# A change to a kernel

A Trainium2 kernel in raw Bass for eight cores. Each change is traced through the code before it is run; then its result is given, and at the end why.

## The inputs

From the reference program:

~~~python
kernel_name = 'mk_prb_d1_jaxref_2048_6486e7'
def setup_inputs(seed: int = 0):
    np.random.seed(seed)
    _w = jnp.asarray
    def _L0_attn_setup():
        import jax, jax.numpy as jnp
        import numpy as np
        D_MODEL = 2048
        NUM_HEADS = 16
        NUM_GROUPS = 4
        HEAD_DIM = D_MODEL // NUM_HEADS
        ROPE_THETA = 10000.0
        def apply_rope(x):
            B, S, H, Dh = x.shape
            inv_freq = 1.0 / ROPE_THETA ** (jnp.arange(0, Dh, 2, dtype=jnp.float32) / Dh)
            pos = jnp.arange(S, dtype=jnp.float32)
            ang = pos[:, None] * inv_freq[None, :]
            cos = jnp.cos(ang)[None, :, None, :]
            sin = jnp.sin(ang)[None, :, None, :]
            x1 = x[..., 0::2]
            x2 = x[..., 1::2]
            r1 = x1 * cos - x2 * sin
            r2 = x1 * sin + x2 * cos
            return jnp.stack([r1, r2], axis=-1).reshape(B, S, H, Dh)
        key = jax.random.key(seed)
        kx, kq, kk, kv, ko = jax.random.split(key, 5)
        B, S = (4, 4096)
        x = jax.random.normal(kx, (B, S, D_MODEL), dtype=jnp.float32)
        init = 0.02
        Wq = jax.random.normal(kq, (D_MODEL, D_MODEL), dtype=jnp.float32) * init
        Wk = jax.random.normal(kk, (D_MODEL, D_MODEL), dtype=jnp.float32) * init
        Wv = jax.random.normal(kv, (D_MODEL, D_MODEL), dtype=jnp.float32) * init
        Wo = jax.random.normal(ko, (D_MODEL, D_MODEL), dtype=jnp.float32) * init
        return {'x': x, 'Wq': Wq, 'Wk': Wk, 'Wv': Wv, 'Wo': Wo}
    _L0_attn_in = _L0_attn_setup()
    def _L0_ffn_setup():
        import jax, jax.numpy as jnp
        import numpy as np
        DIM = 2048
        HID = 5632
        ZERO_POINT = 128.0
        def _qlinear(x, wq, scale):
            W = (wq.astype(jnp.float32) - ZERO_POINT) * scale[:, None]
            return jnp.einsum('bsd,hd->bsh', x, W)
        key = jax.random.key(seed)
        ks = jax.random.split(key, 7)
        B, S = (4, 2048)
        sg = jax.random.uniform(ks[1], (HID,)) * (0.02 / np.sqrt(DIM)) + 0.0001
        su = jax.random.uniform(ks[3], (HID,)) * (0.02 / np.sqrt(DIM)) + 0.0001
        sd = jax.random.uniform(ks[5], (DIM,)) * (0.02 / np.sqrt(HID)) + 0.0001
        return {'x': jax.random.normal(ks[0], (B, S, DIM), dtype=jnp.float32), 'wq_gate': jax.random.randint(ks[2], (HID, DIM), 0, 256, dtype=jnp.int32), 's_gate': sg, 'wq_up': jax.random.randint(ks[4], (HID, DIM), 0, 256, dtype=jnp.int32), 's_up': su, 'wq_down': jax.random.randint(ks[6], (DIM, HID), 0, 256, dtype=jnp.int32), 's_down': sd}
    _L0_ffn_in = _L0_ffn_setup()
    _d = {
        "L0_attn_x": _L0_attn_in["x"],
        "L0_attn_Wq": _L0_attn_in["Wq"],
        "L0_attn_Wk": _L0_attn_in["Wk"],
        "L0_attn_Wv": _L0_attn_in["Wv"],
        "L0_attn_Wo": _L0_attn_in["Wo"],
        "L0_ffn_wq_gate": _L0_ffn_in["wq_gate"],
        "L0_ffn_s_gate": _L0_ffn_in["s_gate"],
        "L0_ffn_wq_up": _L0_ffn_in["wq_up"],
        "L0_ffn_s_up": _L0_ffn_in["s_up"],
        "L0_ffn_wq_down": _L0_ffn_in["wq_down"],
        "L0_ffn_s_down": _L0_ffn_in["s_down"],
    }
    _x0 = _d["L0_attn_x"]
    _d["L0_attn_x"] = jax.random.normal(jax.random.fold_in(jax.random.key(seed), 1), (2, 8192, 2048), dtype=_x0.dtype)
    del _x0
    return _d
~~~

## The kernel

This version passes the check below. Parts that the changes do not touch are left out, as marked.

~~~python
import numpy as np
import contextlib
import ml_dtypes
import concourse.bass as bass
import concourse.mybir as mybir
from concourse.bass_utils import run_bass_kernel_spmd
F32 = mybir.dt.float32
BF16 = mybir.dt.bfloat16
U8 = mybir.dt.uint8
AF = mybir.ActivationFunctionType
ALU = mybir.AluOpType
AX = mybir.AxisListType
D = 2048
HID = 5632
NH = 16
T = 2048
CH = 1024
NCH = 2
# ... lines 19 to 24 left out
KB = 1024
GP = (10, 12)
GOFF = (0, 10)
NG = len(GP)
X1A, X2B, DAB, S1, SA, SB, S2 = range(7)
# ... lines 30 to 44 left out
        un = Unit(kind, c, len(units), n[kind], nj)
# ... lines 46 to 67 left out
def build_program():
    nc = bass.Bass("TRN2", target_bir_lowering=False)
    dx = nc.dram_tensor("x", [T, D], F32, kind="ExternalInput").ap()
    dwq = nc.dram_tensor("wq", [8, 128, 4096], BF16, kind="ExternalInput").ap()
    dwk = nc.dram_tensor("wk", [8, 128, 4096], BF16, kind="ExternalInput").ap()
    dwv = nc.dram_tensor("wv", [8, 128, 4096], BF16, kind="ExternalInput").ap()
    dwo = nc.dram_tensor("wo", [8, 128, 4096], BF16, kind="ExternalInput").ap()
    dwg = nc.dram_tensor("wg", [22, 128, 4096], U8, kind="ExternalInput").ap()
    dwu = nc.dram_tensor("wu", [22, 128, 4096], U8, kind="ExternalInput").ap()
    dwd = nc.dram_tensor("wd", [8, 128, 11264], U8, kind="ExternalInput").ap()
    dsg = nc.dram_tensor("sg", [44, 128], F32, kind="ExternalInput").ap()
    dsu = nc.dram_tensor("su", [44, 128], F32, kind="ExternalInput").ap()
    dsd = nc.dram_tensor("sd", [16, 128], F32, kind="ExternalInput").ap()
    deye = nc.dram_tensor("eye", [128, 128], F32, kind="ExternalInput").ap()
    dmska = nc.dram_tensor("mska", [9, 128], BF16, kind="ExternalInput").ap()
# ... lines 83 to 88 stand in the diff
        k = names[name] = names.get(name, 0) + 1
        return nc.alloc_sbuf_tensor_at(f"{name}_{k}", shape, dt, offset=BASE + o)
    X7 = at("X7", [128, 7 * 4096], BF16, 0)
    Qb = at("Qb", [128, 16384], BF16, 56 * KB)
    Vb = at("Vb", [128, 16384], BF16, 88 * KB)
# ... lines 94 to 100 stand in the diff
    act7 = at("act7", [128, 7 * 12 * 512], BF16, 116 * KB)
    VTS = at("vT_s", [128, 3 * 528], BF16, 194 * KB)
    ON = [at("o_n", [128, 512], BF16, 198 * KB + 1024 * k) for k in range(3)]
    RAW = {
        "qkv": [at("raw", [128, 4096], BF16, o * KB) for o in (152, 160)],
        "ef": [at("raw", [128, 6144], BF16, o * KB) for o in (56, 68)],
    }
    DF = {
        "qkv": [at("wdf", [128, 5120], BF16, o * KB) for o in (174, 184)],
        "first": [at("wdf", [128, 5120], BF16, 182 * KB)],
        "ef": [at("wdf", [128, 7680], BF16, o * KB) for o in (80, 95)],
    }
    SNAP = {
        "qkv": [at("snap", [128, 512], F32, (168 + 2 * k) * KB) for k in range(3)],
        "ef": [at("snap", [128, 512], F32, (110 + 2 * k) * KB) for k in range(3)],
    }
    STW = [at("stw", [128, 2048], F32, o * KB) for o in (176, 184)]
    TMP = at("acttmp", [128, 1024], BF16, 200 * KB)
    G = at("gate", [128, 2048], BF16, 105 * KB)
    ST = {
        "fa": [at("st", [128, 2048], F32, o * KB) for o in (186, 194)],
# ... lines 122 to 128 stand in the diff
        nonlocal m
        m = (m + 63) // 64 * 64
        t = at(name, shape, dt, m)
        m += nbytes
        return t
    eye_f = ata("eye_f", [128, 128], F32, 512)
    eye_b = ata("eye_b", [128, 128], BF16, 256)
# ... lines 136 to 142 left out
    eps_t = ata("eps_t", [128, 1], F32, 16)
    bn6 = ata("bn6", [128, 96], F32, 384)
    mv2 = ata("mv2", [128, 8], F32, 32)
    stdt = ata("stdt", [128, 4], F32, 16)
    rstd = ata("rstd", [128, 4], F32, 16)
    nmr = ata("nmr", [128, 4], F32, 16)
    ri4 = ata("ri4", [128, 12], F32, 48)
    assert BASE + m <= 229376 - 512, f"sbuf over budget: {BASE + m}"
    pq = nc.alloc_psum_tensor("pq", [128, 2048], F32)
    p3 = pq[:, 1536:2048]
    pb4 = nc.alloc_psum_tensor("pb4", [128, 1024], BF16)
    pb5 = nc.alloc_psum_tensor("pb5", [128, 1024], BF16)
    pb6 = nc.alloc_psum_tensor("pb6", [128, 1024], BF16)
    pb7 = nc.alloc_psum_tensor("pb7", [128, 1024], BF16)
    BA = [pq[:, 0:512], pb4[:].bitcast(F32)]
    BB = [pq[:, 512:1024], pb5[:].bitcast(F32)]
# ... lines 159 to 165 stand in the diff
    stx = contextlib.ExitStack()
    def sem(name):
        return stx.enter_context(nc.semaphore(name))
# ... lines 169 to 173 left out
    s_r8 = [sem(f"s_r8{k}") for k in range(2)]
    s_do = [sem(f"s_do{k}") for k in range(2)]
    s_acc = [sem(f"s_acc{k}") for k in range(2)]
# ... lines 177 to 182 stand in the diff
    a_std = sem("a_std")
    v_rc = sem("v_rc")
    v_nmr = sem("v_nmr")
    a_xn = sem("a_xn")
    p_tr = sem("p_tr")
    a_xnt = sem("a_xnt")
    v_xnt = sem("v_xnt")
    v_xs = sem("v_xs")
    p_scl = sem("p_scl")
    a_scl = sem("a_scl")
    p_prod = sem("p_prod")
    v_df = sem("v_df")
    a_ct = sem("a_ct")
    a_sn = sem("a_sn")
    v_c = sem("v_c")
# ... lines 198 to 203 left out
    v_f = sem("v_f")
    p_tp = sem("p_tp")
    v_y = sem("v_y")
# ... lines 207 to 218 left out
    DW = [dwq, dwk, dwv]
    UNITS = schedule()
    PER = len(UNITS) // NCH
    QKV0, WO0 = 0, 24
    EF0 = 32
    FZ0 = PER - 8
    TILES = (0, 4, 1, 5, 2, 6, 3, 7)
# ... lines 226 to 235 left out
    def view(t, off, dims):
        row = t[:].ap[0][0]
        return bass.AP(t, off, [[row, 128]] + dims)
    def operand(un, name, j):
        if un.kind in ("qkv", "gate", "up"):
# ... lines 241 to 260 left out
    def by8(ap):
        return ap.rearrange("p (g i) -> p g i", i=8)
    def issue_x(e, c, k, half):
# ... lines 264 to 271 stand in the diff
        def load_raw(un):
            u = un.u
            if un.kind == "qkv":
                if u - un.c * PER >= 2:
                    e.wait_ge(v_df, 2 * (u - 2) + 2)
                    e.wait_ge(p_prod, 7 * (u - 2) + 2)
                elif un.c > 0:
                    e.wait_ge(p_prod, 7 * PER * un.c)
                src = DW[un.mat][un.pr]
            else:
                if un.op == 0:
                    e.wait_ge(p_av, NBAT * un.c + 15)
                elif un.op == 1:
                    e.wait_ge(p_av, NBAT * un.c + 31)
                else:
                    e.wait_ge(v_df, 2 * (u - 2) + 2)
# ... lines 288 to 293 stand in the diff
                e.wait_ge(v_c, 6 * un.u + 6)
                e.dma_start(scr[un.c, un.op], STW[0][:]).then_inc(s_do[0], 16)
            else:
                e.wait_ge(a_we, 2 * un.i + 2)
                e.wait_ge(v_c, 6 * un.u + 6)
                e.dma_start(scr[un.c, un.op], STW[1][:]).then_inc(s_do[1], 16)
        def load_last(un):
# ... lines 301 to 304 left out
            if un.op >= 2:
                e.wait_ge(v_f, 4 * (un.i - 1))
            else:
                e.wait_ge(p_prod, 7 * (un.c * PER + FZ0))
            e.dma_start(ST["fz"][k][:], scr[un.c, un.op]).then_inc(s_scr[k], 16)
            if un.op >= 2:
                e.wait_ge(s_y[k], 32 * n)
            rows = dx[un.c * CH:(un.c + 1) * CH, :].rearrange("(h p) cc -> p h cc", p=128)
            e.dma_start(XR[k][:].rearrange("p (h cc) -> p h cc", h=8),
                        rows[:, :, un.op * 256:(un.op + 1) * 256]).then_inc(s_res[k], 16)
        def store_last(un):
            k = un.op % 2
            for h in range(2):
                e.wait_ge(v_y, 2 * un.i + h + 1)
                rows = dy[un.c * CH + h * 512:un.c * CH + (h + 1) * 512, :].rearrange("(j p) cc -> p j cc", p=128)
                e.dma_start(rows[:, :, un.op * 256:(un.op + 1) * 256],
# ... lines 321 to 343 stand in the diff
    def gpsimd_program(e):
        e.dma_start(eye_f[:], deye).then_inc(s_eye, 16)
        e.dma_start(scl_stage[0:44, 0:128], dsg).then_inc(s_scl, 16)
        e.dma_start(scl_stage[0:44, 128:256], dsu).then_inc(s_scl, 16)
        e.dma_start(scl_stage[0:16, 256:384], dsd).then_inc(s_scl, 16)
        e.dma_start(mkA[:], dmska).then_inc(s_msk, 16)
        e.dma_start(mkB[:], dmskb).then_inc(s_msk, 16)
        def load_raw(un):
            u = un.u
            e.wait_ge(v_df, 2 * (u - 2) + 2)
            e.wait_ge(p_prod, 7 * (u - 2) + 2)
            if un.kind == "gate":
                src = dwg[GOFF[un.g] + un.j]
            elif un.kind == "up":
                src = dwu[GOFF[un.g] + un.j]
            else:
                src = dwd[un.op][:, GOFF[un.g] * 512:(GOFF[un.g] + un.nj) * 512]
            e.dma_start(RAW["ef"][u % 2][:, 0:un.nj * 512], src).then_inc(s_r8[u % 2], 16)
# ... lines 362 to 368 left out
        for c in range(NCH):
            base = c * PER
# ... lines 371 to 377 left out
    def tensor_program(e):
# ... lines 379 to 391 left out
        def wait_c(w):
# ... lines 393 to 402 left out
            else:
                e.wait_ge(v_f, 4 * w.i + 2)
        def product(un, bank, weights, k, name, first, last):
            for j in range(un.nj):
                if un.kind in ("fa", "fz") and un.op == 0 and j == un.nj - 1 and name in (SB, SA, DAB):
                    e.wait_ge(v_as, 3 * (22 * un.c + GOFF[un.g] + GP[un.g] - 1) + 1 + (SB, SA, DAB).index(name))
                ins = e.matmul(bank[un.u % 2], weights(un, k, j), operand(un, name, j),
                               start=(first and j == 0), stop=(j == un.nj - 1), skip_group_check=True)
            ins.then_inc(p_prod, 1)
        def unit(un):
            u, s = un.u, un.u % 2
            k = u - un.c * PER
            w = UNITS[u - 2] if u >= 2 else None
# ... lines 416 to 422 stand in the diff
                e.wait_ge(a_vt, NBAT * (un.c + 1))
                e.wait_ge(v_at, 20 * un.c + 17)
            if un.kind in ("fa", "fz") and un.op == 0:
# ... lines 426 to 430 left out
            else:
                e.wait_ge(s_raw[s], 16 * loads(un))
# ... lines 433 to 438 stand in the diff
            if un.kind == "qkv" and un.mat == 2:
                scores(un.c, 4 * un.pr)
            if w is not None:
# ... lines 442 to 447 stand in the diff
            product(un, BA, diff, D1, DAB, True, True)
            e.wait_ge(a_sn, 3 * u + 1)
            e.wait_ge(v_df, 2 * u + 2)
            product(un, BB, diff, D5, X2B, False, True)
            if un.kind == "fz" and un.op > 0:
                transposes(UNITS[u - 1])
            if un.kind == "qkv" and un.mat == 2:
                scores(un.c, 4 * un.pr + 1)
            e.wait_ge(a_sn, 3 * u + 2)
            product(un, BC, diff, D2, X1A, False, True)
# ... lines 458 to 468 stand in the diff
        def scores(c, b):
            t = NBAT * c + b
            if b == 0:
                last = UNITS[c * PER + 15]
                e.wait_ge(a_qe, 2 * last.i + 2)
                e.wait_ge(v_c, 6 * last.u + 6)
# ... lines 475 to 482 left out
            e.matmul(pS, mkA[:], mkB[:], start=False, stop=True).then_inc(p_sc, 1)
        def transposes(un):
            s = un.u % 2
            ot = OT[un.op % 2]
            e.wait_ge(v_f, 4 * un.i + 4)
            for h, bank, tiles in ((0, BAh[s], (2, 1)), (1, pb7[:], (0, 3))):
                if h == 1:
                    e.wait_ge(v_y, 2 * un.i)
                for j in range(4):
                    for b in range(2):
                        o = tiles[b] * 512 + j * 128
                        ins = e.transpose(bank[:, j * 256 + b * 128:j * 256 + (b + 1) * 128], ot[:, o:o + 128], eye_b[:])
                ins.then_inc(p_tp, 1)
        e.wait_ge(v_const, 4)
        for c in range(NCH):
            for i in range(8):
                n = 8 * c + i
# ... lines 500 to 526 stand in the diff
            def product_v(b):
                t = NBAT * c + b
                e.wait_ge(a_vt, t + 1)
# ... lines 530 to 534 left out
                for j in range(4):
                    g = BLOCKS[b] * 4 + j
                    o = (b % 2) * 1024 + j * 256
                    ins = e.matmul(pq[:, o:o + 129], Qb[:, g * 128:(g + 1) * 128],
                                   VTS[:, b % 3 * 528 + j * 132:b % 3 * 528 + j * 132 + 129], start=True, stop=True)
                ins.then_inc(p_av, 1)
            def back(b):
# ... lines 542 to 545 left out
                for j in range(4):
                    ins = e.transpose(pOT[b % 2][:, j * 128:(j + 1) * 128], ON[b % 3][:, j * 128:(j + 1) * 128], eye_b[:])
# ... lines 548 to 550 left out
            e.wait_ge(v_c, 6 * last.u + 6)
            for b in range(NBAT):
# ... lines 553 to 555 left out
                for j in range(4):
                    g = BLOCKS[b] * 4 + j
                    ins = e.transpose(pVT[b % 2][:, j * 128:(j + 1) * 128], Vb[:, g * 128:(g + 1) * 128], eye_b[:])
                ins.then_inc(p_vt, 1)
# ... lines 560 to 562 left out
                    back(b - 2)
            product_v(NBAT - 1)
            back(NBAT - 2)
# ... lines 566 to 572 stand in the diff
            k = u - un.c * PER
            raw, df = RAW[stage(un)][u % 2], df_of(un)
            if un.ct >= 0:
                e.wait_ge(s_r8[u % 2], 16 * loads(un))
            else:
                e.wait_ge(s_raw[u % 2], 16 * loads(un))
            if k < 2:
                e.wait_ge(p_prod, 7 * PER * un.c)
            elif k == WO0:
                e.wait_ge(p_prod, 7 * u)
            elif k == WO0 + 1:
                e.wait_ge(p_vt, NBAT * (un.c + 1))
            elif k == WO0 + 2:
                e.wait_ge(p_av, NBAT * (un.c + 1))
            else:
                e.wait_ge(p_prod, 7 * (u - 2) + 7)
            e.tensor_tensor(view(df, 0, [[n, 3], [1, n]]), view(raw, 0, [[n, 3], [1, n]]),
                            view(raw, 3 * n, [[0, 3], [1, n]]), ALU.subtract).then_inc(v_df, 1)
            e.tensor_tensor(view(df, 3 * n, [[n, 2], [1, n]]), view(raw, n, [[n, 2], [1, n]]),
                            view(raw, 0, [[0, 2], [1, n]]), ALU.subtract).then_inc(v_df, 1)
        def unit(un):
            u, s, i = un.u, un.u % 2, un.i
            k = u - un.c * PER
# ... lines 596 to 601 stand in the diff
            e.wait_ge(v_c, 6 * u + 1)
            e.tensor_tensor(s1[:], s4[:], s1[:], ALU.add).then_inc(v_c, 1)
            if un.kind == "fz":
                e.wait_ge(s_scr[un.op % 2], 16 * (i // 2 + 1))
                ot, st = OT[un.op % 2], ST["fz"][un.op % 2]
                if un.op >= 2:
                    e.wait_ge(p_tp, 2 * (i - 1))
            e.wait_ge(p_prod, 7 * u + 4)
            e.wait_ge(v_c, 6 * u + 2)
            e.tensor_tensor(s4[:], s4[:], BB[s], ALU.subtract).then_inc(v_c, 1)
# ... lines 612 to 664 left out
            if un.kind == "up":
                e.wait_ge(v_c, 6 * u + 6)
                e.scalar_tensor_tensor(act(X2B, un.j), s1[:], suT[:, h1:h1 + 1], G[:, 1536:2048],
                                       ALU.mult, ALU.mult).then_inc(v_a, 1)
# ... lines 669 to 671 left out
                e.tensor_tensor(view(act7, o + SB * 512, [[512, 2], [1, 512]]), tmp,
                                view(act7, o + X2B * 512, [[0, 2], [1, 512]]), ALU.add).then_inc(v_as, 1)
                e.tensor_tensor(view(act7, o + S1 * 512, [[512, 2], [1, 512]]), tmp,
                                view(act7, o + X1A * 512, [[0, 2], [1, 512]]), ALU.add).then_inc(v_as, 1)
                e.tensor_tensor(act(DAB, un.j), act(X1A, un.j), act(X2B, un.j), ALU.subtract).then_inc(v_as, 1)
            if un.kind == "fz":
                e.wait_ge(v_c, 6 * u + 6)
                e.scalar_tensor_tensor(ot[:, 1536:2048], s1[:], sdT[:, o1:o1 + 1], st[:, 1536:2048],
                                       ALU.mult, ALU.add).then_inc(v_f, 1)
        def add_rows(un):
            s, k = un.u % 2, un.op % 2
            e.wait_ge(s_res[k], 16 * (un.i // 2 + 1))
            e.wait_ge(p_tp, 2 * un.i + 1)
# ... lines 685 to 690 stand in the diff
        for c in range(NCH):
            def stats(i):
                n = 8 * c + i
                sl = n % 4
                e.wait_ge(s_x[sl], 32 * (n // 4 + 1))
                if n >= 4:
                    e.wait_ge(a_xn, 2 * (n - 3))
                for j in range(4):
                    ins = e.bn_stats(bn6[:, 24 * sl + 6 * j:24 * sl + 6 * j + 6], xbuf[sl][:, 512 * j:512 * (j + 1)])
                ins.then_inc(v_bn, 1)
                e.wait_ge(v_bn, n + 1)
                e.bn_aggr(mv2[:, 2 * sl:2 * sl + 2], bn6[:, 24 * sl:24 * sl + 24]).then_inc(v_agg, 1)
                if n == 0:
                    e.wait_ge(s_eye, 16)
                    e.tensor_copy(eye_b[:], eye_f[:]).then_inc(v_const, 1)
                e.wait_ge(a_std, n + 1)
                e.reciprocal(rstd[:, sl:sl + 1], stdt[:, sl:sl + 1]).then_inc(v_rc, 1)
                e.wait_ge(v_rc, n + 1)
                e.tensor_scalar(nmr[:, sl:sl + 1], mv2[:, 2 * sl:2 * sl + 1], rstd[:, sl:sl + 1], -1.0,
                                ALU.mult, ALU.mult).then_inc(v_nmr, 1)
            def evict_xnt(i):
                n = 8 * c + i
# ... lines 713 to 750 stand in the diff
                b = attn[1][:].rearrange("p (h t) -> p h t", t=512)
                x1a, x2a, x1b, x2b = a[:, 0:8, t], a[:, 8:16, t], b[:, 0:8, t], b[:, 8:16, t]
                s1 = asum[S1][:].rearrange("p (h t) -> p h t", t=512)[:, :, t]
                sa = asum[SA][:].rearrange("p (h t) -> p h t", t=512)[:, :, t]
                dab = asum[DAB][:].rearrange("p (h t) -> p h t", t=512)[:, :, t]
                if n == 0:
                    e.wait_ge(a_at, NBAT * c + 8 * (q + 1))
                    e.tensor_tensor(s1, x1a, x1b, ALU.add).then_inc(v_at, 1)
                elif n == 1:
                    e.wait_ge(v_at, 20 * c + 5 * q + 1)
                    e.tensor_tensor(x1b, x1b, x2b, ALU.add).then_inc(v_at, 1)
                elif n == 2:
                    e.tensor_tensor(sa, x1a, x2a, ALU.add).then_inc(v_at, 1)
                elif n == 3:
                    e.tensor_tensor(dab, x1a, x2b, ALU.subtract).then_inc(v_at, 1)
# ... lines 766 to 770 left out
            for b in range(NBAT):
# ... lines 772 to 776 left out
                e.reciprocal(ri4[:, b % 3 * 4:b % 3 * 4 + 4].rearrange("p (g o) -> p g o", o=1),
                             pq[:, o:o + 1024].rearrange("p (g d) -> p g d", d=256)[:, :, 128:129]).then_inc(v_ri, 1)
# ... lines 779 to 781 left out
                e.tensor_tensor(ON[b % 3][:].rearrange("p (g d) -> p g d", d=128),
                                pq[:, o:o + 1024].rearrange("p (g d) -> p g d", d=256)[:, :, 0:128],
                                view(ri4, b % 3 * 4, [[1, 4], [0, 128]]), ALU.mult).then_inc(v_on, 1)
                if b >= 11 and (b - 11) % 8 < 5:
                    attn_sum((b - 11) // 8, (b - 11) % 8)
                if b == 26:
                    diffs(UNITS[c * PER + WO0])
            for n in range(5):
# ... lines 790 to 796 stand in the diff
            e.wait_ge(s_r8[u % 2], 16 * loads(un))
            e.wait_ge(v_df, 2 * u + 2)
            w = view(RAW["ef"][u % 2], 0, [[3 * n, 2], [1, n]])
            e.activation(w, w, AF.Identity, bias=zp_t[:]).then_inc(a_ct, 1)
        def wait_s4(w):
            if w.kind == "up":
                e.wait_ge(v_a, 4 * w.i + 3)
            elif w.kind == "fz":
                e.wait_ge(v_f, 4 * w.i + 3)
            elif w.kind == "gate":
# ... lines 807 to 809 left out
            else:
                e.wait_ge(v_c, 6 * w.u + 5)
        def wait_s1(w):
            if w.kind == "up":
                e.wait_ge(v_a, 4 * w.i + 4)
            elif w.kind == "fz":
                e.wait_ge(v_f, 4 * w.i + 4)
            elif w.kind == "gate":
                e.wait_ge(a_g, 4 * w.i + 4)
            elif w.kind == "fa":
                e.wait_ge(a_f, 4 * w.i + 4)
            else:
                e.wait_ge(v_c, 6 * w.u + 6)
        def unit(un):
            u, s, i = un.u, un.u % 2, un.i
            k = u - un.c * PER
# ... lines 826 to 831 stand in the diff
            e.activation(s3[:], BB[s], AF.Copy).then_inc(a_sn, 1)
            e.wait_ge(p_prod, 7 * u + 2)
            if w is not None:
                wait_s4(w)
            e.activation(s4[:], BC[s], AF.Copy).then_inc(a_sn, 1)
            if un.kind == "qkv" and un.mat == 2:
                exponentials(un.c, 4 * un.pr)
            e.wait_ge(p_prod, 7 * u + 3)
# ... lines 840 to 845 stand in the diff
                if un.mat == 2:
                    exponentials(un.c, 4 * un.pr + 1)
                e.wait_ge(v_c, 6 * u + 4)
                e.activation(qkv_dst(un, 1, 0), by8(BC[s]), AF.Copy).then_inc(a_qe, 1)
# ... lines 850 to 852 left out
            if un.kind == "wo":
# ... lines 854 to 856 left out
                e.wait_ge(v_c, 6 * u + 3)
                e.activation(st[:, 0:512], BB[s], AF.Copy).then_inc(a_we, 1)
                e.wait_ge(v_c, 6 * u + 4)
                e.activation(st[:, 512:1024], BC[s], AF.Copy).then_inc(a_we, 1)
# ... lines 861 to 876 left out
            if un.kind == "fa":
# ... lines 878 to 881 left out
                e.wait_ge(v_c, 6 * u + 3)
                e.activation(st[:, 0:512], BB[s], AF.Copy, scale=sdT[:, o0:o0 + 1]).then_inc(a_f, 1)
                e.wait_ge(v_c, 6 * u + 4)
                e.activation(st[:, 512:1024], BC[s], AF.Copy, scale=sdT[:, o1:o1 + 1]).then_inc(a_f, 1)
                if ahead is not None:
                    center(ahead)
                e.wait_ge(v_c, 6 * u + 5)
                e.activation(st[:, 1024:1536], s4[:], AF.Copy, scale=sdT[:, o0:o0 + 1]).then_inc(a_f, 1)
                e.wait_ge(v_c, 6 * u + 6)
                e.activation(st[:, 1536:2048], s1[:], AF.Copy, scale=sdT[:, o1:o1 + 1]).then_inc(a_f, 1)
        def exponentials(c, b):
            t = NBAT * c + b
# ... lines 894 to 935 stand in the diff
                t = NBAT * c + b
                e.wait_ge(p_ot, t + 1)
                half, at32 = BLOCKS[b] // 16, BLOCKS[b] % 16 * 4
                e.activation(attn[half][:].rearrange("p (h gg i) -> p h gg i", gg=64, i=8)[:, :, at32:at32 + 4, :],
                             pOT[b % 2][:, 0:512].rearrange("p (g h i) -> p h g i", g=4, i=8), AF.Copy).then_inc(a_at, 1)
            for b in range(NBAT):
# ... lines 942 to 945 left out
                e.activation(view(VTS, b % 3 * 528, [[132, 4], [1, 128]]),
                             pVT[b % 2][:, 0:512].rearrange("p (g d) -> p g d", d=128), AF.Copy).then_inc(a_vt, 1)
# ... lines 948 to 1009 left out
~~~

## The check

Each version is built for the chip and then run in the instruction-level simulator with its race detector on. The run must end, and the outputs must be finite and agree with the reference within bounds. A version can fail by a data race, a semaphore race, a deadlock, NaN or inf, wrong values, a read of memory that it has not written, or a refusal by the build. The simulator fills memory that was never written with NaN and refuses most reads of bytes that still belong to an earlier tile.

## Change 1, to the kernel above

~~~diff
--- before.py
+++ after.py
@@ -83,6 +83,7 @@
     dmskb = nc.dram_tensor("mskb", [9, 512], BF16, kind="ExternalInput").ap()
     dy = nc.dram_tensor("y", [T, D], F32, kind="ExternalOutput").ap()
     scr = nc.dram_tensor("scr", [NCH, 8, 128, 2048], F32).ap()
+    xns = nc.dram_tensor("xns", [8, 128, 2048], BF16).ap()
     BASE = 17408
     names = {}
     def at(name, shape, dt, o):
@@ -94,7 +95,10 @@
     Kb = at("Kb", [128, 16384], BF16, 120 * KB)
     xbuf = [at("xbuf", [128, 2048], F32, (56 + 8 * k) * KB) for k in range(4)]
     xn_b = [at("xn_b", [128, 2048], BF16, (88 + 4 * k) * KB) for k in range(4)]
-    TX = at("TX", [128, 8192], BF16, 104 * KB)
+    TX = [at("TX", [128, 8192], BF16, o * KB) for o in (104, 92)]
+    xpre = at("xpre", [128, 2048], F32, 194 * KB)
+    xpre_n = at("xpre_n", [128, 2048], BF16, 194 * KB)
+    xn_l = [at("xn_l", [128, 2048], BF16, o * KB) for o in (24, 28, 32, 36, 56, 60, 64, 80)]
     attn = [at("attn", [128, 8192], BF16, (120 + 16 * k) * KB) for k in range(2)]
     asum = {S1: at("asum", [128, 4096], BF16, 152 * KB), SA: at("asum", [128, 4096], BF16, 160 * KB),
             DAB: at("asum", [128, 4096], BF16, 168 * KB)}
@@ -122,7 +126,7 @@
         "fz": [at("st", [128, 2048], F32, o * KB) for o in (0, 8)],
     }
     OT = [at("outT", [128, 2048], BF16, o * KB) for o in (16, 20)]
-    XR = [at("xres", [128, 2048], F32, o * KB) for o in (24, 32)]
+    XR = [at("xres", [128, 2048], F32, o * KB) for o in (40, 48)]
     scl_stage = at("scl_stage", [44, 384], F32, 120 * KB)
     m = 202 * KB
     def ata(name, shape, dt, nbytes):
@@ -159,7 +163,7 @@
     BC = [pq[:, 1024:1536], pb6[:].bitcast(F32)]
     BF = [p3, p3]
     BAh = [pq[:, 0:512].bitcast(BF16), pb4[:]]
-    PBQ = [pb4, pb5, pb6, pb7]
+    PBQ = [pq[:, 512 * k:512 * (k + 1)].bitcast(BF16) for k in range(4)]
     pS = pb7[:].bitcast(F32)
     pVT = [pb4, pb5]
     pOT = [pb6, pb7]
@@ -177,6 +181,10 @@
     s_scr = [sem(f"s_scr{k}") for k in range(2)]
     s_res = [sem(f"s_res{k}") for k in range(2)]
     s_y = [sem(f"s_y{k}") for k in range(2)]
+    s_pre = sem("s_pre")
+    s_pst = sem("s_pst")
+    s_xl = [sem(f"s_xl{k}") for k in range(8)]
+    a_pn = sem("a_pn")
     v_const = sem("v_const")
     v_bn = sem("v_bn")
     v_agg = sem("v_agg")
@@ -264,8 +272,6 @@
         n = 8 * c + k
         if k >= 4:
             e.wait_ge(a_xn, 2 * (n - 3))
-        elif c > 0:
-            e.wait_ge(p_prod, 7 * PER * c)
         rows = c * CH + TILES[k] * 128 + 64 * half
         e.dma_start(xbuf[n % 4][64 * half:64 * half + 64, :], dx[rows:rows + 64, :]).then_inc(s_x[n % 4], 16)
     def sync_program(e):
@@ -288,6 +294,15 @@
                     e.wait_ge(p_prod, 7 * (u - 2) + 2)
                 src = dwo[un.op]
             e.dma_start(RAW[stage(un)][u % 2][:, 0:4096], src).then_inc(s_raw[u % 2], 16)
+        def load_ahead(i):
+            rows = CH + TILES[i] * 128
+            e.wait_ge(s_pst, 16 * i)
+            e.dma_start(xpre[:], dx[rows:rows + 128, :]).then_inc(s_pre, 16)
+        def store_ahead(i):
+            e.wait_ge(a_pn, i + 1)
+            e.dma_start(xns[i], xpre_n[:]).then_inc(s_pst, 16)
+        def load_rows(i):
+            e.dma_start(xn_l[i][:], xns[i]).then_inc(s_xl[i], 16)
         def store_partial(un):
             if un.op % 2 == 0:
                 e.wait_ge(a_we, 2 * un.i + 2)
@@ -321,23 +336,44 @@
                             XR[k][:, h * 1024:(h + 1) * 1024].rearrange("p (j cc) -> p j cc", j=4)).then_inc(s_y[k], 16)
         for c in range(NCH):
             base = c * PER
-            for k in range(8):
-                issue_x(e, c, k, 0)
-                if k == 3:
-                    load_raw(UNITS[base])
-                    load_raw(UNITS[base + 1])
+            if c == 0:
+                for k in range(8):
+                    issue_x(e, c, k, 0)
+                    if k == 3:
+                        load_raw(UNITS[base])
+                        load_raw(UNITS[base + 1])
+                load_ahead(0)
             for k in range(2, 24 + 2):
                 load_raw(UNITS[base + k])
+                if c == 0 and k % 2 == 1 and k < 18:
+                    store_ahead((k - 3) // 2)
+                if c == 0 and k % 2 == 0 and 4 <= k < 18:
+                    load_ahead((k - 2) // 2)
             for k in range(8):
                 if k + 2 < 8:
                     load_raw(UNITS[base + WO0 + k + 2])
                 store_partial(UNITS[base + WO0 + k])
             load_last(UNITS[base + FZ0])
             load_last(UNITS[base + FZ0 + 1])
+            if c + 1 < NCH:
+                e.wait_ge(s_pst, 16 * 8)
+                for i in range(4):
+                    load_rows(i)
             for k in range(8):
+                if c + 1 < NCH and k == 7:
+                    load_raw(UNITS[base + PER])
+                    load_raw(UNITS[base + PER + 1])
                 store_last(UNITS[base + FZ0 + k])
                 if k + 2 < 8:
                     load_last(UNITS[base + FZ0 + k + 2])
+                if c + 1 < NCH and k == 4:
+                    e.wait_ge(v_df, 2 * (base + FZ0 + 6) + 2)
+                    e.wait_ge(p_prod, 7 * (base + FZ0 + 6) + 2)
+                    for i in range(4, 7):
+                        load_rows(i)
+                if c + 1 < NCH and k == 5:
+                    e.wait_ge(p_prod, 7 * (base + FZ0 + 7))
+                    load_rows(7)
         for k in range(2):
             e.wait_ge(s_y[k], 32 * 4 * NCH)
         e.nop()
@@ -416,7 +452,7 @@
             if k == 0:
                 e.wait_ge(a_xnt, 8 * (un.c + 1))
                 e.wait_ge(v_xnt, 8 * (un.c + 1))
-                e.wait_ge(v_xs, 12 * (un.c + 1))
+                e.wait_ge(v_xs, 5 * un.c + 1)
             if k == WO0:
                 e.wait_ge(v_on, NBAT * (un.c + 1))
                 e.wait_ge(a_at, NBAT * (un.c + 1))
@@ -433,6 +469,8 @@
             product(un, BB, block, 0, SB, True, True)
             if w is not None:
                 wait_c(w)
+            if k == 0:
+                e.wait_ge(v_xs, 5 * un.c + 2)
             if k == WO0:
                 e.wait_ge(v_at, 20 * un.c + 18)
             product(un, BC, block, 3, SA, True, True)
@@ -442,6 +480,8 @@
                 e.wait_ge(v_c, 6 * w.u + 5)
                 if w.kind == "fz":
                     e.wait_ge(v_y, 2 * w.i + 1)
+            if k == 0:
+                e.wait_ge(v_xs, 5 * un.c + 3)
             if k == WO0:
                 e.wait_ge(v_at, 20 * un.c + 19)
             e.wait_ge(v_df, 2 * u + 1)
@@ -458,11 +498,15 @@
             if un.kind == "qkv" and un.mat == 2:
                 scores(un.c, 4 * un.pr + 2)
             e.wait_ge(a_sn, 3 * u + 3)
+            if k == 0:
+                e.wait_ge(v_xs, 5 * un.c + 4)
             if k == WO0:
                 e.wait_ge(v_at, 20 * (un.c + 1))
             product(un, BA, diff, D7, S2, False, True)
             if un.kind == "qkv" and un.mat == 2:
                 scores(un.c, 4 * un.pr + 3)
+            if k == 0:
+                e.wait_ge(v_xs, 5 * un.c + 5)
             if u > 0:
                 e.wait_ge(v_c, 6 * u)
             product(un, BF, diff, D6, S1, True, True)
@@ -500,27 +544,33 @@
                 for h in range(2):
                     g = 2 * n + h
                     pb = PBQ[g % 4]
-                    e.wait_ge(a_xn, g + 1)
+                    if c == 0:
+                        e.wait_ge(a_xn, g + 1)
+                    else:
+                        e.wait_ge(s_xl[i], 16)
                     if i >= 2:
                         if h == 0:
                             e.wait_ge(a_xnt, n - 1)
                         else:
                             e.wait_ge(v_xnt, n - 1)
                     elif c > 0:
-                        e.wait_ge(v_y, 16 * c)
-                        e.wait_ge(v_f, 32 * c)
+                        e.wait_ge(v_y, 16 * c - 2)
+                        if i == 1 and h == 1:
+                            e.wait_ge(v_c, 6 * PER * c)
+                    src = xn_b[n % 4] if c == 0 else xn_l[i]
                     for j in range(8):
                         kc = h * 8 + j
-                        ins = e.transpose(pb[:, j * 128:(j + 1) * 128],
-                                          xn_b[n % 4][:, kc * 128:(kc + 1) * 128], eye_b[:])
+                        ins = e.transpose(pb[:, j * 128:(j + 1) * 128], src[:, kc * 128:(kc + 1) * 128], eye_b[:])
                     ins.then_inc(p_tr, 1)
+                if c > 0 and i == 1:
+                    transposes(UNITS[c * PER - 1])
             if c == 0:
                 e.wait_ge(s_scl, 48)
-                e.transpose(p3[0:128, 0:44], scl_stage[0:44, 0:128], eye_f[0:44, 0:44]).then_inc(p_scl, 1)
+                e.transpose(pS[0:128, 0:44], scl_stage[0:44, 0:128], eye_f[0:44, 0:44]).then_inc(p_scl, 1)
                 e.wait_ge(a_scl, 1)
-                e.transpose(p3[0:128, 44:88], scl_stage[0:44, 128:256], eye_f[0:44, 0:44]).then_inc(p_scl, 1)
+                e.transpose(pS[0:128, 44:88], scl_stage[0:44, 128:256], eye_f[0:44, 0:44]).then_inc(p_scl, 1)
                 e.wait_ge(a_scl, 2)
-                e.transpose(p3[0:128, 88:104], scl_stage[0:16, 256:384], eye_f[0:16, 0:16]).then_inc(p_scl, 1)
+                e.transpose(pS[0:128, 88:104], scl_stage[0:16, 256:384], eye_f[0:16, 0:16]).then_inc(p_scl, 1)
                 e.wait_ge(a_scl, 3)
             for k in range(WO0):
                 unit(UNITS[c * PER + k])
@@ -566,7 +616,8 @@
             back(NBAT - 1)
             for k in range(WO0, PER):
                 unit(UNITS[c * PER + k])
-            transposes(UNITS[(c + 1) * PER - 1])
+            if c + 1 == NCH:
+                transposes(UNITS[(c + 1) * PER - 1])
     def vector_program(e):
         def diffs(un):
             u, n = un.u, un.nj * 128
@@ -596,6 +647,8 @@
             s3, s4, s1 = SNAP[stage(un)]
             if k not in (WO0 - 1, PER - 1):
                 diffs(UNITS[u + 1])
+            if un.c == 0 and k < 16 and k % 2 == 1:
+                scale_ahead(k // 2)
             e.wait_ge(a_sn, 3 * u + 2)
             e.tensor_tensor(s4[:], s3[:], s4[:], ALU.add).then_inc(v_c, 1)
             e.wait_ge(a_sn, 3 * u + 3)
@@ -685,6 +738,25 @@
             e.tensor_tensor(XR[k][:, 0:1024], BAh[s], XR[k][:, 0:1024], ALU.add).then_inc(v_y, 1)
             e.wait_ge(p_tp, 2 * un.i + 2)
             e.tensor_tensor(XR[k][:, 1024:2048], pb7[:], XR[k][:, 1024:2048], ALU.add).then_inc(v_y, 1)
+        def stats_ahead(i):
+            n = 8 + i
+            sl = n % 4
+            e.wait_ge(s_pre, 16 * (i + 1))
+            for j in range(4):
+                ins = e.bn_stats(bn6[:, 24 * sl + 6 * j:24 * sl + 6 * j + 6], xpre[:, 512 * j:512 * (j + 1)])
+            ins.then_inc(v_bn, 1)
+            e.wait_ge(v_bn, n + 1)
+            if n >= 4:
+                e.wait_ge(a_std, n - 3)
+            e.bn_aggr(mv2[:, 2 * sl:2 * sl + 2], bn6[:, 24 * sl:24 * sl + 24]).then_inc(v_agg, 1)
+        def scale_ahead(i):
+            n = 8 + i
+            sl = n % 4
+            e.wait_ge(a_std, n + 1)
+            e.reciprocal(rstd[:, sl:sl + 1], stdt[:, sl:sl + 1]).then_inc(v_rc, 1)
+            e.wait_ge(v_rc, n + 1)
+            e.tensor_scalar(nmr[:, sl:sl + 1], mv2[:, 2 * sl:2 * sl + 1], rstd[:, sl:sl + 1], -1.0,
+                            ALU.mult, ALU.mult).then_inc(v_nmr, 1)
         e.memset(eps_t[:], EPS).then_inc(v_const, 1)
         e.memset(shift_t[:], SHIFT).then_inc(v_const, 1)
         e.memset(zp_t[:], -128.0).then_inc(v_const, 1)
@@ -713,38 +785,59 @@
                 pb = PBQ[(2 * i + 1) % 4]
                 e.wait_ge(p_tr, 2 * n + 2)
                 if c > 0:
-                    e.wait_ge(s_y[0], 32 * 4 * c)
-                    e.wait_ge(s_y[1], 32 * 4 * c)
+                    e.wait_ge(v_f, 32 * c)
                 col = TILES[i] % 4 * 128
                 if TILES[i] < 4:
-                    dst = view(TX, 4096 + col, [[512, 8], [1, 128]])
+                    dst = view(TX[c], 4096 + col, [[512, 8], [1, 128]])
                 else:
                     dst = view(X7, X2B * 4096 + col, [[512, 8], [1, 128]])
-                e.tensor_copy(dst, pb[:].rearrange("p (k t) -> p k t", t=128)).then_inc(v_xnt, 1)
-            def sums(i):
-                col = TILES[i] % 4 * 128
-                e.wait_ge(a_xnt, 8 * c + i + 1)
-                e.wait_ge(v_xnt, 8 * c + i + 1)
-                tx = view(TX, col, [[4096, 2], [512, 8], [1, 128]])
-                e.tensor_tensor(view(X7, S1 * 4096 + col, [[4096, 2], [512, 8], [1, 128]]), tx,
-                                view(X7, X1A * 4096 + col, [[0, 2], [512, 8], [1, 128]]), ALU.add).then_inc(v_xs, 1)
-                e.tensor_tensor(view(X7, SB * 4096 + col, [[4096, 2], [512, 8], [1, 128]]), tx,
-                                view(X7, X2B * 4096 + col, [[0, 2], [512, 8], [1, 128]]), ALU.add).then_inc(v_xs, 1)
-                e.tensor_tensor(view(X7, DAB * 4096 + col, [[512, 8], [1, 128]]),
-                                view(X7, X1A * 4096 + col, [[512, 8], [1, 128]]),
-                                view(X7, X2B * 4096 + col, [[512, 8], [1, 128]]), ALU.subtract).then_inc(v_xs, 1)
-            for i in range(8):
-                stats(i)
-                if i >= 1:
-                    evict_xnt(i - 1)
-                if i == 3:
-                    diffs(UNITS[c * PER])
-                if i >= 3 and i % 2 == 1:
-                    sums(i - 2)
-            evict_xnt(7)
-            sums(7)
+                e.tensor_copy(dst, pb.rearrange("p (k t) -> p k t", t=128)).then_inc(v_xnt, 1)
+            def x_sum(name):
+                x1a, x2b = X7[:, X1A * 4096:(X1A + 1) * 4096], X7[:, X2B * 4096:(X2B + 1) * 4096]
+                x1b, x2a = TX[c][:, 0:4096], TX[c][:, 4096:8192]
+                dst = X7[:, name * 4096:(name + 1) * 4096]
+                if name == SB:
+                    e.wait_ge(a_xnt, 8 * (c + 1))
+                    e.wait_ge(v_xnt, 8 * (c + 1))
+                    if c > 0:
+                        e.wait_ge(s_y[0], 32 * 4 * c)
+                    e.tensor_tensor(dst, x1b, x2b, ALU.add).then_inc(v_xs, 1)
+                elif name == SA:
+                    e.tensor_tensor(dst, x1a, x2a, ALU.add).then_inc(v_xs, 1)
+                elif name == DAB:
+                    if c > 0:
+                        e.wait_ge(p_tp, 16 * c)
+                    e.tensor_tensor(dst, x1a, x2b, ALU.subtract).then_inc(v_xs, 1)
+                elif name == S2:
+                    if c > 0:
+                        e.wait_ge(s_y[1], 32 * 4 * c)
+                    e.tensor_tensor(dst, x2a, x2b, ALU.add).then_inc(v_xs, 1)
+                else:
+                    e.tensor_tensor(dst, x1a, x1b, ALU.add).then_inc(v_xs, 1)
+            if c == 0:
+                for i in range(8):
+                    stats(i)
+                    if i >= 1:
+                        evict_xnt(i - 1)
+                    if i == 4:
+                        diffs(UNITS[0])
+                evict_xnt(7)
+            else:
+                for i in range(8):
+                    evict_xnt(i)
+                    if i == 1:
+                        add_rows(UNITS[c * PER - 1])
+                    if i == 5:
+                        diffs(UNITS[c * PER])
+            x_sum(SB)
+            x_sum(SA)
+            x_sum(DAB)
+            x_sum(S2)
+            x_sum(S1)
             for k in range(WO0):
                 unit(UNITS[c * PER + k])
+                if c == 0 and k < 16 and k % 2 == 0:
+                    stats_ahead(k // 2)
             def attn_sum(q, n):
                 t = slice(128 * q, 128 * q + 128)
                 a = attn[0][:].rearrange("p (h t) -> p h t", t=512)
@@ -790,7 +883,8 @@
                 attn_sum(3, n)
             for k in range(WO0, PER):
                 unit(UNITS[c * PER + k])
-            add_rows(UNITS[(c + 1) * PER - 1])
+            if c + 1 == NCH:
+                add_rows(UNITS[(c + 1) * PER - 1])
     def scalar_program(e):
         def center(un):
             u, n = un.u, un.nj * 128
@@ -826,6 +920,11 @@
             s3, s4, s1 = SNAP[stage(un)]
             w = UNITS[u - 1] if u > 0 else None
             ahead = UNITS[u + 1] if k + 1 < PER and UNITS[u + 1].ct >= 0 else None
+            if un.c == 0 and k < 16 and k % 2 == 1:
+                n = 8 + k // 2
+                e.wait_ge(v_agg, n + 1)
+                e.activation(stdt[:, n % 4:n % 4 + 1], mv2[:, 2 * (n % 4) + 1:2 * (n % 4) + 2], AF.Sqrt,
+                             bias=eps_t[:]).then_inc(a_std, 1)
             e.wait_ge(p_prod, 7 * u + 1)
             if w is not None:
                 e.wait_ge(v_c, 6 * w.u + 1)
@@ -840,6 +939,11 @@
             if w is not None:
                 wait_s1(w)
             e.activation(s1[:], BA[s], AF.Copy).then_inc(a_sn, 1)
+            if un.c == 0 and k < 16 and k % 2 == 1:
+                sl = k // 2 % 4
+                e.wait_ge(v_nmr, 8 + k // 2 + 1)
+                e.activation(xpre_n[:], xpre[:], AF.Identity, bias=nmr[:, sl:sl + 1],
+                             scale=rstd[:, sl:sl + 1]).then_inc(a_pn, 1)
             if un.kind == "qkv":
                 e.wait_ge(v_c, 6 * u + 3)
                 e.activation(qkv_dst(un, 0, 1), by8(BB[s]), AF.Copy).then_inc(a_qe, 1)
@@ -894,42 +998,45 @@
             e.wait_ge(p_sc, t + 1)
             e.activation(Qb[:, b * 512:(b + 1) * 512], pS, AF.Exp, bias=shift_t[:], scale=RSQ).then_inc(a_exp, 1)
         for c in range(NCH):
-            for i in range(4):
-                issue_x(e, c, i, 1)
             if c == 0:
+                for i in range(4):
+                    issue_x(e, c, i, 1)
                 e.wait_ge(v_const, 3)
             def evict_xnt(i):
                 n = 8 * c + i
                 e.wait_ge(p_tr, 2 * n + 1)
                 if c > 0:
-                    e.wait_ge(s_y[0], 32 * 4 * c)
-                    e.wait_ge(s_y[1], 32 * 4 * c)
+                    e.wait_ge(v_f, 32 * c)
                 col = TILES[i] % 4 * 128
                 if TILES[i] < 4:
                     dst = view(X7, X1A * 4096 + col, [[512, 8], [1, 128]])
                 else:
-                    dst = view(TX, col, [[512, 8], [1, 128]])
-                e.activation(dst, PBQ[(2 * i) % 4][:].rearrange("p (k t) -> p k t", t=128), AF.Copy).then_inc(a_xnt, 1)
-            for i in range(8):
-                n = 8 * c + i
-                sl = n % 4
-                e.wait_ge(v_agg, n + 1)
-                e.activation(stdt[:, sl:sl + 1], mv2[:, 2 * sl + 1:2 * sl + 2], AF.Sqrt, bias=eps_t[:]).then_inc(a_std, 1)
-                e.wait_ge(v_nmr, n + 1)
-                if i >= 4:
-                    e.wait_ge(p_tr, 2 * (n - 3))
-                for h in range(2):
-                    e.activation(xn_b[sl][:, h * 1024:(h + 1) * 1024], xbuf[sl][:, h * 1024:(h + 1) * 1024], AF.Identity,
-                                 bias=nmr[:, sl:sl + 1], scale=rstd[:, sl:sl + 1]).then_inc(a_xn, 1)
-                if i < 4:
-                    issue_x(e, c, i + 4, 1)
-                if i >= 1:
-                    evict_xnt(i - 1)
-            evict_xnt(7)
+                    dst = view(TX[c], col, [[512, 8], [1, 128]])
+                e.activation(dst, PBQ[(2 * i) % 4].rearrange("p (k t) -> p k t", t=128), AF.Copy).then_inc(a_xnt, 1)
+            if c == 0:
+                for i in range(8):
+                    n = 8 * c + i
+                    sl = n % 4
+                    e.wait_ge(v_agg, n + 1)
+                    e.activation(stdt[:, sl:sl + 1], mv2[:, 2 * sl + 1:2 * sl + 2], AF.Sqrt, bias=eps_t[:]).then_inc(a_std, 1)
+                    e.wait_ge(v_nmr, n + 1)
+                    if i >= 4:
+                        e.wait_ge(p_tr, 2 * (n - 3))
+                    for h in range(2):
+                        e.activation(xn_b[sl][:, h * 1024:(h + 1) * 1024], xbuf[sl][:, h * 1024:(h + 1) * 1024], AF.Identity,
+                                     bias=nmr[:, sl:sl + 1], scale=rstd[:, sl:sl + 1]).then_inc(a_xn, 1)
+                    if i < 4:
+                        issue_x(e, c, i + 4, 1)
+                    if i >= 1:
+                        evict_xnt(i - 1)
+                evict_xnt(7)
+            else:
+                for i in range(8):
+                    evict_xnt(i)
             if c == 0:
                 for k, (dst, w) in enumerate(((sgT, 44), (suT, 44), (sdT, 16))):
                     e.wait_ge(p_scl, k + 1)
-                    e.activation(dst[:], p3[0:128, 44 * k:44 * k + w], AF.Copy).then_inc(a_scl, 1)
+                    e.activation(dst[:], pS[0:128, 44 * k:44 * k + w], AF.Copy).then_inc(a_scl, 1)
             for k in range(WO0):
                 unit(UNITS[c * PER + k])
             def put_back(b):
~~~

### Trace

1. Hunks in order.
   - DRAM `xns` is added.
   - `TX` becomes a pair at 104 and 92 KB. `xpre`/`xpre_n` are at 194 KB, and `xn_l` at 24, 28, 32, 36, 56, 60, 64, 80 KB.
   - `XR` moves to 40 and 48 KB. `PBQ` moves to banks 0-3 of `pq`.
   - New semaphores: `s_pre`, `s_pst`, `s_xl[8]`, `a_pn`.
   - `issue_x` loses its c>0 wait.
   - Sync gains `load_ahead`, `store_ahead`, `load_rows`, and the chunk-1 raw loads move.
   - Tensor: `v_xs` waits are split, chunk-1 transposes read `xn_l`, `transposes(UNITS[91])` is deferred, and scale transposes go to `pS`.
   - Vector: `stats_ahead`, `scale_ahead`, `x_sum`, deferred `add_rows`.
   - Scalar: Sqrt and normalise for the ahead tiles, and the chunk-1 loop only evicts.

2. Sizes. The groups give 2·10+8+2·12+8 = 60 units, so PER = 92 and FZ0 = 84. X7 slots are 8 KB: X1A 0, X2B 8, DAB 16, S1 24, SA 32, SB 40, S2 48. The `ata` region does not grow, so no space sum is needed.

3. Ahead pipeline, first trip. `load_ahead(0)` waits `s_pst` 0, and `s_pre` reaches 16. Vector `stats_ahead(0)` runs after unit 0 with n=8: `v_bn` 9, wait `a_std` 5, `v_agg` 9. Scalar unit 1 waits `v_agg` 9 and gives `a_std` 9. Vector unit 1 runs `diffs(2)`, whose load sync issued at k=2, then `scale_ahead(0)` gives `v_nmr` 9. Scalar gives `a_pn` 1. Sync at k=3 waits for that and stores. There is no cycle, because `load_raw(2)` precedes `store_ahead(0)`.

4. Middle and last trips. At k=4, `load_raw(4)` needs `v_df` 6 and `p_prod` 16, then `load_ahead(1)` waits `s_pst` 16. `stats_ahead(1)` after unit 2 waits `s_pre` 32, and `diffs(4)` in unit 3 finds its load issued. The last load is k=16, i=7, waiting `s_pst` 112. The last store is k=17, `store_ahead(7)`, after `a_pn` 8 from scalar unit 15; `s_pst` then reaches 128. Only one ahead DMA is in flight per semaphore, so neither count is ambiguous.

5. Statistics slots. Is `rstd` slot 0 rewritten under a scalar read of n=4? `scale_ahead` waits `a_std` 9, which the scalar engine gives after its earlier activations; its queue is strict FIFO. `mv2` is guarded by `e.wait_ge(a_std, n - 3)`. The in-place normalise writes byte 2i while reading byte 4i, so writes trail reads. Closed.

6. Sums. The old pairs gave S1=x1a+x1b, SA=x1a+x2a, SB=x1b+x2b, S2=x2a+x2b, DAB=x1a-x2b, and the new ones are the same. Product order is SB, SA, DAB, X2B, X1A, S2, S1. Waits 5c+1 to 5c+5 match the order of the `x_sum` calls, and totals are 5 and 10. Rows `CH + TILES[i]*128` are right.

7. `xn_l[0..3]` at 24-40 KB cover S1 and SA, which gate/up products may read. `load_last(FZ0)` first waits `p_prod` 7·84 = 588, and sync then waits `s_pst` 128, which also orders the DRAM read of `xns`. `xn_l[4..6]` at 56-68 KB is exactly `RAW["ef"][0]`; waits `v_df` 182 and `p_prod` 632 free unit 90's raw. `xn_l[7]` at 80 KB lies in unit 90's df, and `p_prod` 637 frees it.

8. Sync deadlock. At k=4, `load_last(90)` is issued before the unit-90 waits. At k=5, `load_last(91)` precedes the wait for 637. At k=7, raw loads need `p_prod` 644, which needs no later sync work. `store_last(91)` needs `v_y` 16; vector supplies it at chunk-1 i=1, after the tensor engine's `transposes(UNITS[91])`. Only already loaded `xn_l[0]` and `xn_l[1]` precede that. Closed.

9. PSUM in chunk 1. Unit 90 used banks 0-2, unit 91 banks 4-6, and both used bank 3. Tile 0 and the first half of tile 1 wait `v_y` 14, so `add_rows(UNITS[90])` has released bank 0. Bank 3 waits `v_c` 552, the same release that the BF product uses. Transposes of 91 use `pb4` and `pb7` after `v_f` 32 and `v_y` 14. At i=2, `a_xnt` 9 and `v_xnt` 9 free banks 0 and 1. The scale transposes in bank 7 alternate through `a_scl`. No conflict.

10. Chunk-1 destinations. Evictions into slots 0-16 KB wait `v_f` 32, the last fz `st` reads. TX[1] at 92-108 KB overlaps unit 91's df at 95-110, but each eviction waits a `p_tr` given after unit 91; matmuls complete in program order. SB is behind `s_y[0]` 128 (XR[0]), S2 behind `s_y[1]` 128 (XR[1]), and DAB behind `p_tp` 16 (OT). S1 and SA follow all transposes via `a_xnt`/`v_xnt` 16.

11. What takes the 194 KB bytes next? `VTS` is 3·528·2 = 3168 bytes at 194 KB, inside `xpre_n`'s 194-198 KB. After unit 23 the scalar engine runs `e.activation(view(VTS, b % 3 * 528, ...` in chunk 0. Is the DMA read of `store_ahead(7)` over by then?

12. That read signals only `s_pst` 128. `s_pst` is new, so every wait on it is in the diff. They are `e.wait_ge(s_pst, 16 * i)`, at most 112, and `e.wait_ge(s_pst, 16 * 8)`. The latter sits on sync after `load_last(UNITS[base + FZ0 + 1])`, some sixty units after VTS is written. `a_pn` 8 orders the write of `xpre_n` before the store, not the store's read before later writers. Later `a_qe` waits cover Scalar's own normalise, not that read.

13. Does another path exist? Sync issues `load_raw(18)` and later ones behind the store, and their `s_raw` is awaited. The Trainium skill's DMA page says that within one queue of one DMA engine a later descriptor's completion means an earlier one has finished reading, so silicon has partial cover here, and the gap of several units is long. The same page names the completion semaphore as the ordering an author has, and says completion is not FIFO per issuing engine. A detector that follows semaphores finds no edge. The lines that set the ones column of VTS are left out, but the printed activation suffices.

14. Of the other tenants, `ON` at 198 KB overlaps only `xpre`'s upper half. That half's DMA writes were awaited by `s_pre`, and its readers are covered by engine order plus later `a_qe` and `v_c` waits. `DF["qkv"][1]` ends at 194 KB. Closed for these two.

15. Weighing. Counts, values, banks and progress all close. One hole remains: in chunk 0 the last `xns` store reads 194-198 KB while no wait ties it to the VTS writes. It stands on every schedule as a missing edge, though timing makes a real overlap unlikely, and a detector that trusts queue order would accept it. The forecast is a data race on VTS against `xpre_n`, held with moderate confidence.

Verdict before the run: it fails with a data race (chance of passing: 44 in 100).

### Result

The version passed the check. It also gave the right result on a Trainium2 chip.

## Why change 1 passed

A near version failed with a data race:

~~~text
PsumBankConflict: PSUM bank conflict (core 0): DVE READ(pq) and the earlier PE WRITE(pq) both use PSUM bank 3, partitions 0-31, and nothing orders them: the earlier instruction is PE instruction #129 and engine DVE is only synchronized with PE instructions through #128.
Prior Instruction I-1133 :  PE Matmult out=[dt.float32@pq_set+1536:[[2048, 128], [1, 44]]] in=[dt.float32@eye_f_1_105_set:[[128, 44], [1, 44]], dt.float32@scl_stage_1_104_set:[[384, 44], [1, 128]]] start_tensor_calc=True stop_tensor_calc=True is_transpose=True tile_size=(64, 128) tile_position=(0, 0)  update:S[p_scl]++1
[cut]
~~~

From that version to this one:

~~~diff
--- before.py
+++ after.py
@@ -567,9 +567,9 @@
             if c == 0:
                 e.wait_ge(s_scl, 48)
-                e.transpose(p3[0:128, 0:44], scl_stage[0:44, 0:128], eye_f[0:44, 0:44]).then_inc(p_scl, 1)
+                e.transpose(pS[0:128, 0:44], scl_stage[0:44, 0:128], eye_f[0:44, 0:44]).then_inc(p_scl, 1)
                 e.wait_ge(a_scl, 1)
-                e.transpose(p3[0:128, 44:88], scl_stage[0:44, 128:256], eye_f[0:44, 0:44]).then_inc(p_scl, 1)
+                e.transpose(pS[0:128, 44:88], scl_stage[0:44, 128:256], eye_f[0:44, 0:44]).then_inc(p_scl, 1)
                 e.wait_ge(a_scl, 2)
-                e.transpose(p3[0:128, 88:104], scl_stage[0:16, 256:384], eye_f[0:16, 0:16]).then_inc(p_scl, 1)
+                e.transpose(pS[0:128, 88:104], scl_stage[0:16, 256:384], eye_f[0:16, 0:16]).then_inc(p_scl, 1)
                 e.wait_ge(a_scl, 3)
             for k in range(WO0):
@@ -785,4 +785,6 @@
                 pb = PBQ[(2 * i + 1) % 4]
                 e.wait_ge(p_tr, 2 * n + 2)
+                if c > 0:
+                    e.wait_ge(v_f, 32 * c)
                 col = TILES[i] % 4 * 128
                 if TILES[i] < 4:
@@ -1035,5 +1037,5 @@
                 for k, (dst, w) in enumerate(((sgT, 44), (suT, 44), (sdT, 16))):
                     e.wait_ge(p_scl, k + 1)
-                    e.activation(dst[:], p3[0:128, 44 * k:44 * k + w], AF.Copy).then_inc(a_scl, 1)
+                    e.activation(dst[:], pS[0:128, 44 * k:44 * k + w], AF.Copy).then_inc(a_scl, 1)
             for k in range(WO0):
                 unit(UNITS[c * PER + k])
~~~

The risky place is the end of chunk 0's prologue. `PBQ` now uses banks 0 to 3 of `pq`, and tile 7's second half (g = 15) goes to bank 3, which `evict_xnt(7)` reads on the Vector engine after `p_tr` 16. The Tensor engine has done 8 · 16 = 128 transposes by then.

In the near version its next instruction, #129, wrote `p3[0:128, 0:44]` in that same bank after only `s_scl` 48. The message names this pair: DVE is synchronized through #128, and `p_scl` is the increment of the write. Disjoint columns would not help: the PSUM page makes two engines on one bank and quadrant a collision, the same rule that the message applies.

The passing version sends the three scale transposes to `pS`, in bank 7, which no prologue tile uses. `a_scl` 1 and 2 separate the later writes from the Scalar engine's reads, and `a_scl` 3 holds the Tensor engine before the units. Bank 3 is first rewritten in unit 0, behind `e.wait_ge(v_xnt, 8 * (un.c + 1))`, so its last eviction is over. Before the change `PBQ` lay in banks 4 to 7, so `p3` was free for the scales. The other difference, the `v_f` wait in the Vector engine's `evict_xnt`, applies only for `c > 0` and does not touch the reported pair, which is in chunk 0.

The trace in hindsight. The forecast was wrong. Step 12 is right that no wait for `s_pst` 128 stands before the `VTS` writes; steps 13 and 15 turned that into "no order". `load_raw(18)` follows `store_ahead(7)` on the sync queue, both are 128-partition copies (k = 16, the same engines), and unit 18 waits for its full `s_raw` count long before `VTS` is written. Within one queue of one DMA engine a later packet's write comes after an earlier packet's read, so the store has finished reading `xpre_n`. Its warning about completion order concerns a later DMA on fewer engines, which step 13 did not check. "A detector that follows semaphores finds no edge" was assumed; the run reported no race, though it does not print which edge was credited. The passing version therefore does not have the named fault.

Step 9 examined bank reuse in chunk 1 and gave the scale transposes one line. It never set chunk 0's `evict_xnt(7)` on bank 3 against the next Tensor write, and did not name the `v_xnt` 8 wait.

To carry over. When transpose targets move to other PSUM banks, list every other user of the new banks and find the wait between the last eviction and the next write. Before calling a DMA's read unordered, check whether a later awaited DMA on the same queue uses the same engines.
